# A change to a kernel

A Trainium2 kernel in raw Bass. Each change is traced through the code before it is run; then its result is given, and at the end why.

## The inputs

The reference program's inputs, by name, type and shape:

~~~text
x: float32 [3125, 256]
src: int32 [100000]
dst: int32 [100000]
edge_attr_32: float32 [100000, 32]
edge_type_3: int32 [100000]
L0_gnn_W_layer: float32 [256, 256]
L0_gnn_b_layer: float32 [256]
L0_gnn_w_a1: float32 [1, 256]
L0_gnn_b_a1: float32 [1]
L0_gnn_w_a2: float32 [1, 256]
L0_gnn_b_a2: float32 [1]
L0_ffn_attention_mask: float32 [8, 1, 1, 256]
L0_ffn_wr: float32 [256, 1]
L0_ffn_br: float32 [1]
L0_ffn_w1: float32 [256, 1024]
L0_ffn_b1: float32 [1024]
L0_ffn_w2: float32 [1024, 256]
L0_ffn_b2: float32 [256]
L1_gnn_weights: float32 [3, 3, 256, 256]
L1_gnn_roots: float32 [3, 256, 256]
L1_gnn_biases: float32 [3, 256]
L1_gnn_edge_w: float32 [32, 256]
L1_gnn_edge_b: float32 [256]
L1_ffn_Wr: float32 [256, 8]
L1_ffn_br: float32 [8]
L1_ffn_W1: float32 [8, 256, 512]
L1_ffn_b1: float32 [8, 512]
L1_ffn_W2: float32 [8, 512, 256]
L1_ffn_b2: float32 [8, 256]
L1_ffn_gamma: float32 [256]
L1_ffn_beta: float32 [256]
~~~

## The kernel

This version passes the check below. Parts that the changes do not touch are left out, as marked.

~~~python
import math
from contextlib import ExitStack
import concourse.bass as bass
from concourse import mybir
FP32 = mybir.dt.float32
BF16 = mybir.dt.bfloat16
FP16 = mybir.dt.float16
INT32 = mybir.dt.int32
ALU = mybir.AluOpType
ACT = mybir.ActivationFunctionType
X_AXIS = mybir.AxisListType.X
ds = bass.ds
P = 128
N = 3125
D = 256
# ... lines 16 to 19 left out
EP, EC = 125, 800
R = 3
F_ATTR = 32
# ... lines 23 to 25 left out
NE, FE = 8, 512
HID = 1024
BKT_A, BKT_B = NT, R * NT
def slots_tiles(buckets):
    return -(-((E + buckets * (P - 1)) // P) // 8) * 8
TA, TB = slots_tiles(BKT_A), slots_tiles(BKT_B)
QB = TB // 4
TURN = 8
# ... lines 34 to 43 stand in the diff
    ctx = ExitStack()
    with ctx:
        def sb(name, shape, dt=FP32):
            return ctx.enter_context(nc.sbuf_tensor(name, shape, dt))[:]
        sems = {}
        def S(name):
            if name not in sems:
                sems[name] = ctx.enter_context(nc.semaphore(name))
            return sems[name]
# ... lines 53 to 58 left out
        def landed_before(l, h):
            return (64 * turns_G(h) if h < 5 else 0) + l * 64 * ((TB // 4 - h + XG - 1) // XG)
        def fed_before(l, h):
            staged = 2 * 16 * (EC // 80) if h >= 4 else 0
            return staged + (0 if l is None else (16 * turns_A(h) if h < 4 else 0) + l * 16 * turns(h))
        def dram(name, shape, dt=FP32):
            return nc.dram_tensor(name, shape, dt, kind="Internal").ap()
        def due(value):
            return not isinstance(value, int) or value > 0
        class Steps:
            def __init__(self, eng, name):
                self.eng, self.name, self.n = eng, name, 0
            def did(self, ins):
                ins.then_inc(S(self.name), 1)
                self.n += 1
            def settle(self):
                self.eng.wait_ge(S(self.name), self.n)
            def run(self, ins):
                self.did(ins)
                self.settle()
        def looped(eng, n, body):
            body(0)
            with eng.Fori(1, n - 1) as i:
                body(i)
            body(n - 1)
        x_mem = sb("x_mem", [P, NT * D])
        x_sb = x_mem.rearrange("p (t d) -> p t d", d=D)
        xnt_mem = sb("xnt_mem", [P, NT * D + NT * HC])
# ... lines 87 to 89 left out
        acc_mem = sb("acc_mem", [P, (BKT_B + 1) * AC])
        acc = acc_mem.rearrange("p (w c) -> p w c", c=AC)
        sort_mem = sb("sort_mem", [P, 7 * EC])
        keyA, keyB = (sort_mem[:EP, k * EC // 2:(k + 1) * EC // 2].bitcast(BF16) for k in range(2))
        dstm, segp = (sort_mem[:EP, (1 + k) * EC:(2 + k) * EC] for k in range(2))
# ... lines 95 to 101 stand in the diff
            v = z_mem[:, lo:lo + n]
            return v if dt == FP32 else v.bitcast(dt)
        iota = sb("iota", [P, P])
        iota_col = sb("iota_col", [P, 1])
        iota_b = sb("iota_b", [P, P], BF16)
        ident = sb("ident", [P, P])
        ident_b = sb("ident_b", [P, P], BF16)
# ... lines 109 to 113 left out
        small = sb("small", [P, 512])
# ... lines 115 to 127 left out
        winge = acc_mem[:, o:o + TB]; o += TB
# ... lines 129 to 134 left out
        lone = acc_mem[:EP, o:o + 2 * 256].bitcast(FP16).rearrange("p (h k s) -> p h k s", h=2, k=4); o += 2 * 256
        lput = acc_mem[:EP, o:o + 2 * 512].bitcast(FP16).rearrange("p (h k v s) -> p h k v s", h=2, k=4, v=2); o += 2 * 512
        acc_end = (BKT_B + 1) * AC
        assert o <= acc_end, o
# ... lines 139 to 153 stand in the diff
        tone = xn_mem[:EP, o:o + 8 * TA // 2].bitcast(FP16).rearrange("p (h k t) -> p h k t", h=2, k=4)
# ... lines 155 to 198 left out
        real = small[:, 457:458]
        b1_sb = small[:, 460:468]
        br_sb = small[:, 468:469]
        low = z(0, P)
# ... lines 203 to 216 stand in the diff
        flat = sort_mem[:, 8 * D:16 * D].rearrange("p (h m d) -> p h m d", h=2, m=4)
        inv = small[:, 320:395]
        biased = z(5000, D)
        gate = small[:, 0:64]
# ... lines 221 to 232 left out
        BODIES = EC // 20
# ... lines 234 to 240 left out
        def _(sp):
# ... lines 242 to 262 left out
            def keep(i, quads=10):
                for j in range(quads):
                    h, turn = j % 5, 2 * i + j // 5
# ... lines 266 to 270 left out
            sp.wait_ge(S("addr_ready"), BODIES)
            for u in range(2):
                sp.wait_ge(S(f"edges_stored{u}"), BODIES // 2 * 16)
            def stage_edges(n):
                for u in range(4):
                    if due(n * 320):
                        sp.wait_ge(S(f"edges_put{u}"), n * 320)
                        sp.sem_inc(S("passed"), 1)
                    i = 4 * n + u
                    sp.dma_start(stB[:EP, u, :, :].rearrange("p c w -> p (c w)"),
# ... lines 281 to 289 stand in the diff
            for l in range(LAYERS):
# ... lines 291 to 297 left out
            recs = recB_d.rearrange("(p t) w -> p (t w)", p=P)
            for l in range(LAYERS):
# ... lines 300 to 305 left out
                        .then_inc(S("state_stored"), 16)
# ... lines 307 to 327 stand in the diff
            sp.dma_start(x_sb, x2_d.rearrange("(t p) d -> p t d", p=P)).then_inc(S("x2_moved"), 16)
# ... lines 329 to 356 left out
        def _(pool):
# ... lines 358 to 378 left out
            def gather_h(i, quads=10):
                for j in range(quads):
                    h, turn, Q = j % 5, 2 * i + j // 5, 10 * i + j
                    if due(turn * 16):
                        pool.wait_ge(S(f"kept{h}"), turn * 16)
# ... lines 384 to 386 left out
                    pool.sem_inc(S("passed_pool"), 1)
                    for k in range(4):
                        pool.indirect_dma_start(
                            out=pay[:, h, k, :], out_offset=None, in_=h_d,
# ... lines 391 to 397 stand in the diff
                for u in range(4):
                    pool.wait_ge(S(f"fed{4 + u}"), n * 32 + 32)
                    pool.sem_inc(S("passed_pool"), 1)
# ... lines 401 to 404 left out
            pool.wait_ge(S("filled"), 16 * (-(-(TB // 8) // 27)))
            looped(pool, BODIES // 4, scatter_edges)
            for l in range(LAYERS):
# ... lines 408 to 417 left out
                def gather_x(i, quads=TURN):
                    for h in range(quads):
# ... lines 420 to 424 left out
                        for k in range(4):
                            pool.indirect_dma_start(
                                out=xg[h % XG][:, k, :], out_offset=None, in_=x_d,
                                in_offset=bass.IndirectOffsetOnAxis(ap=reci[h][:, k, W_SRC:W_SRC + 1], axis=0))\
                                .then_inc(S(f"landed{h % XG}"), 16)
# ... lines 430 to 432 left out
        def _(act):
            a = nc.scalar
            attr = t["edge_attr_32"].rearrange("(p e) f -> p (e f)", e=EC)
            def sqrt_of_var(n):
                if due(n):
                    act.wait_ge(S("var_ready"), n)
# ... lines 439 to 445 stand in the diff
                nb = s["nb"]
                act.wait_ge(S("base_ready"), s["n"] + 1)
                for k in range(3):
                    act.dma_start(s["base_d"][k, :].rearrange("(k j b) -> j k b", j=100, b=nb),
                                  base_p[k][:100, :8 * nb].rearrange("j (k b) -> j k b", b=nb)).then_inc(S("base_stored"), 16)
                act.wait_ge(S("base_stored"), s["n"] * 48 + 48)
            def load_rows(i, h):
                if due(4 * i + 2 * h - 2):
# ... lines 454 to 473 stand in the diff
            store_base(SORT_B)
# ... lines 475 to 477 left out
            def put_values(Q, h):
# ... lines 479 to 481 left out
                for k in range(4):
                    c = ds(4 * Q + k, 1)
                    a.activation(lput[:, h, k, 0, :], lone[:, h, k, :], ACT.Copy, scale=dstm[:, c]).then_inc(S("values_put"), 1)
# ... lines 485 to 489 left out
            def stage_quad(Q, h, turn):
                if due(Q - 4):
                    act.wait_ge(S("v_ready"), Q - 4)
                if due(turn * 64):
                    act.wait_ge(S(f"landed{h}"), turn * 64)
                act.sem_inc(S("passed"), 1)
                a.activation(gidx[:, h, :], recA[:, ds(Q * 4, 4), 0], ACT.Copy).then_inc(S("act_stepG"), 1)
                a.activation(gseg[:, h, :], recA[:, ds(Q * 4, 4), 1], ACT.Copy).then_inc(S("act_stepG"), 1)
                act.wait_ge(S("act_stepG"), Q * 2 + 2)
                act.sem_inc(S("passed"), 1)
                act.sem_inc(S("gidx_staged"), 1)
            def gather_side(n):
                for u in range(2):
# ... lines 503 to 512 stand in the diff
                        for h in range(2):
# ... lines 514 to 530 stand in the diff
                act.wait_ge(S("oneh_turned"), Q + 1)
                if due(Q - 1):
                    act.wait_ge(S("am_ready"), Q - 1)
                a.activation(onet[:, h, :, :].rearrange("p k s -> p (k s)"), bank[h], ACT.Copy)\
                    .then_inc(S("onet_ready"), 1)
            def weigh(Q, h, n):
# ... lines 537 to 539 left out
                act.wait_ge(S(f"fed{h}"), fed_before(None, h) + n * 16 + 16)
# ... lines 541 to 597 left out
            for u in range(2):
                act.wait_ge(S(f"edges_stored{u}"), BODIES // 2 * 16)
# ... lines 600 to 604 left out
            act.dma_start(w_row, tok_d.broadcast_to([P, NP_])).then_inc(S("router_row"), 16)
            act.wait_ge(S("mod_w_loaded"), 48)
            hidden(0, ACT.Gelu_apprx_tanh)
            sqrt_of_var(3)
# ... lines 609 to 628 stand in the diff
                act.wait_ge(S("flushed_b"), l * TB + TB)
                a_flat = lambda tt, h: [
                    a.activation(flat[:, h, r, :], acc_mem[:, ds((tt + r * NT) * AC, D)], ACT.Copy,
                                 scale=inv[:, ds(tt + r * NT, 1)]) for r in range(R)
                ] + [a.activation(flat[:, h, 3, :], xn_mem[:, ds(tt * D, D)], ACT.Copy)]
                def flatten(tt, h):
                    if due(2 * tt - 2):
                        act.wait_ge(S("flat_turned"), l * 2 * NT + 2 * tt - 2)
                    act.sem_inc(S("passed"), 1)
# ... lines 638 to 654 left out
        def _(pe):
            m = nc.tensor
            pe.wait_ge(S("const_ready"), 1)
            def count(s):
                nb, cols, n_ = s["nb"], s["cols"], s["n"]
# ... lines 660 to 672 left out
                for half in range(2):
                    pe.wait_ge(S("rows_copied"), n_ * 2 + half + 1)
                    G = s["bodies"] * 2
                    for c in range(cols):
                        last = m.transpose(bank[2 + half][:nb, c * G:(c + 1) * G], prod[half][:G, c * nb:(c + 1) * nb],
# ... lines 678 to 682 left out
                for k in range(8):
                    last = m.transpose(bank[3][:100, k * nb:(k + 1) * nb] if k * nb + nb <= 512 else
# ... lines 685 to 818 left out
            def turn_all(n, ready):
                for tt in range(NT):
# ... lines 821 to 823 left out
                    for k in range(2):
                        last = m.transpose(bank[tt % 2][:, k * P:(k + 1) * P], xn[:, tt, k * P:(k + 1) * P], ident)
                    last.then_inc(S("xn_all"), 1)
            def two_products(n):
                def up(c, m_):
                    for j in range(8):
                        if due(c * 8 + j - 3):
                            pe.wait_ge(S("hid_ready"), n * 56 + c * 8 + j - 3)
                        for k in range(2):
                            last = m.matmul(bank[j % 4][:, :m_], w1_sb[:, k, j * P:(j + 1) * P], xt[:, k, ds(c * 512, m_)],
                                            start=(k == 0), stop=(k == 1))
                        last.then_inc(S("up_done"), 1)
                def down(c, h, m_):
                    pe.wait_ge(S("hid_ready"), n * 56 + c * 8 + 8)
                    for q in range(m_ // P):
                        if due(c * 4 + q - 3):
                            pe.wait_ge(S("tok_added"), n * NT + c * 4 + q - 3)
                        for j in range(8):
                            last = m.matmul(bank[4 + q][:, :D], hid_sb[:, h, j, q * P:(q + 1) * P], w2_sb[:, j, :],
# ... lines 843 to 858 left out
            m.transpose(bank[7][:NT, :P], tok_w, ident).then_inc(S("router_pe"), 1)
# ... lines 860 to 862 left out
            for l in range(LAYERS):
                if l == 0:
                    pe.wait_ge(S("edge_w_ready"), 1)
# ... lines 866 to 909 stand in the diff
                    pe.wait_ge(S("flat_ready"), l * NT + tt + 1)
                    if due(2 * tt - 2):
                        pe.wait_ge(S("turn_copied"), l * 2 * NT + 2 * tt - 2)
                    for b in range(2):
                        for r in range(4):
                            last = m.transpose(bank[2 * h + b][:, r * P:(r + 1) * P],
                                               flat[:, h, 2 * b + r // 2, (r % 2) * P:(r % 2 + 1) * P], ident)
                        last.then_inc(S("flat_turned"), 1)
                def apply(tt, h):
# ... lines 919 to 921 left out
                    o_ = bank[4 + h][:, :D]
                    for r in range(8):
                        last = m.matmul(o_, turned[:, h, r * P:(r + 1) * P], lw[:, l, r, :], start=(r == 0), stop=(r == 7))
# ... lines 925 to 939 left out
            for k in range(2):
                last = m.matmul(bank[6][0:1, 0:NE], small[:, 490 + k:491 + k], wr_sb[:, k, :], start=(k == 0), stop=(k == 1))
# ... lines 942 to 948 left out
        def _(dve):
# ... lines 950 to 973 left out
            def count(s):
# ... lines 975 to 990 left out
                G = s["bodies"] * 2
# ... lines 992 to 1027 left out
                st.run(v.tensor_tensor(base_p[2][:100, full], base_r[:100, full], base_p[1][:100, full], ALU.subtract))
                dve.sem_inc(S("base_ready"), 1)
                dve.wait_ge(S("win_summed"), n_ + 1)
# ... lines 1031 to 1038 stand in the diff
                    dve.wait_ge(S("ranked"), q + 1)
                    v.tensor_tensor(prod[k % 2][:, :10 * BKT_A], bank[k % 2][:EP, :10 * BKT_A],
                                    hot(SORT_A, k, q)[:EP], ALU.mult).then_inc(S("rank_masked"), 1)
# ... lines 1042 to 1046 left out
                v.tensor_scalar(slotf[:, ds(i * 40, 40)], slotg[:, :40], 0.0, None, ALU.add).then_inc(S("slots_kept"), 1)
# ... lines 1048 to 1054 left out
            def late_onehots(i):
                for k in range(4):
                    kr = hot_late(k)[:EP].rearrange("p (c b) -> p c b", b=BKT_B)
# ... lines 1058 to 1068 stand in the diff
                v.tensor_tensor(prodL[k % 2][:, :5 * BKT_B], bank[2 + k % 2][:EP, :5 * BKT_B],
                                hot_late(k)[:EP], ALU.mult).then_inc(S("rank_masked"), 1)
                dve.wait_ge(S("rank_masked"), GROUPS_A + q + 1)
# ... lines 1072 to 1081 stand in the diff
                v.tensor_copy(slot_i, slotgL).then_inc(S("slots_kept"), 1)
                dve.wait_ge(S("slots_kept"), kept + i * 3 + 1)
                v.tensor_single_scalar(row_i, slot_i, 127, ALU.bitwise_and).then_inc(S("slots_kept"), 1)
                v.tensor_single_scalar(slot_i, slot_i, 7, ALU.logical_shift_right).then_inc(S("slots_kept"), 1)
# ... lines 1086 to 1148 left out
            dve.sem_inc(S("htab_ready"), 1)
# ... lines 1150 to 1187 left out
                    dve.sem_inc(S("passed"), 1)
                v.tensor_reduce(vmax[:, ds(Q * 4, 4)], bank[h].rearrange("p (k e) -> p k e", k=4), X_AXIS, ALU.max)\
                    .then_inc(S("v_maxed"), 1)
            def select(Q, h, g_, turn):
# ... lines 1192 to 1195 left out
                for k in range(4):
                    last = v.tensor_scalar(vsel[:, h, k, :], iota, gseg[:, g_, k:k + 1], pay[:, g_, k, HC - 1:HC],
                                           ALU.is_equal, ALU.mult)
                last.then_inc(S("v_ready"), 1)
                v.tensor_scalar(recA[:, ds(Q * 4, 4), 0], pay[:, g_, :, HC - 1], 0.0, None, ALU.add).then_inc(S("a2_kept"), 1)
                if not (isinstance(Q, int) and Q == 0):
                    maxima(Q - 1, 1 - h)
            def gather_side(n):
# ... lines 1204 to 1210 stand in the diff
                    late_group(i, 1)
# ... lines 1212 to 1218 stand in the diff
            looped(dve, BODIES // 2, gather_side)
            select(5 * BODIES, 0, 0, BODIES)
            select(5 * BODIES + 1, 1, 1, BODIES)
# ... lines 1222 to 1228 left out
            for c, src in enumerate((ta1, tm)):
                st.run(v.tensor_copy(tbl[:, :, c, 0], src))
                st.run(v.tensor_tensor(src, src, tbl[:, :, c, 0], ALU.subtract))
# ... lines 1232 to 1248 stand in the diff
                v.tensor_tensor(seg1[:, h, :, :], iota.rearrange("p (a s) -> p a s", a=1).broadcast_to([P, 4, P]),
                                recA[:, ds(Q * 4, 4), 1:2].broadcast_to([P, 4, P]), ALU.is_equal)\
# ... lines 1251 to 1255 left out
            def logit_sum(Q, h):
                am = amv[:, h, 0:8].rearrange("p (k c) -> p k c", c=2)
                dve.wait_ge(S("am_read"), Q + 1)
                v.tensor_tensor(amv[:, h, 8:12], am[:, :, 0], recA[:, ds(Q * 4, 4), 0], ALU.add).then_inc(S("lin_step"), 1)
# ... lines 1260 to 1263 left out
            def logit_less(Q, h):
                am = amv[:, h, 0:8].rearrange("p (k c) -> p k c", c=2)
                dve.wait_ge(S("lin_step"), Q * 2 + 2)
                v.tensor_tensor(amv[:, h, 12:16], amv[:, h, 8:12], am[:, :, 1], ALU.subtract).then_inc(S("logit_ready"), 1)
# ... lines 1268 to 1272 left out
            def attend(i, quads=4):
                for h in range(quads):
                    Q = 4 * i + h
# ... lines 1276 to 1283 stand in the diff
                        onehot(Q + 3, (h + 3) % 4)
# ... lines 1285 to 1307 stand in the diff
            st.run(v.reciprocal(rs, rs))
            for tt in range(NT):
                st.did(v.scalar_tensor_tensor(x_sb[:, tt, :], acc[:, tt, :D], rs[:, tt:tt + 1], x_sb[:, tt, :],
                                              ALU.mult, ALU.add))
            st.settle()
            dve.sem_inc(S("x1_ready"), 1)
# ... lines 1314 to 1336 left out
            for tt in range(NT):
# ... lines 1338 to 1349 left out
                st.run(v.scalar_tensor_tensor(y, y, cf, xn[:, tt, :], ALU.mult, ALU.add))
                st.run(v.tensor_tensor(x_sb[:, tt, :], x_sb[:, tt, :], y, ALU.add))
# ... lines 1352 to 1371 stand in the diff
            for l in range(LAYERS):
                if l:
                    dve.wait_ge(S("flat_ready"), (l - 1) * NT + NT)
# ... lines 1375 to 1416 stand in the diff
                    st.run(v.reciprocal(inv, inv))
                dve.sem_inc(S("inv_ready"), 1)
# ... lines 1419 to 1472 left out
            G = lambda a_, b_: gate[0:1, a_:b_]
# ... lines 1474 to 1553 left out
~~~

## The check

Each version is built for the chip and then run in the instruction-level simulator with its race detector on. The run must end, and the outputs must be finite and agree with the reference within bounds. A version can fail by a data race, a semaphore race, a deadlock, NaN or inf, wrong values, a read of memory that it has not written, or a refusal by the build. The simulator fills memory that was never written with NaN and refuses most reads of bytes that still belong to an earlier tile.

## Change 1, to the kernel above

~~~diff
--- before.py
+++ after.py
@@ -34,10 +34,9 @@
 XG = 8
 assert TB // 4 % TURN == 6
 assert TA // 4 == EC // 4 + 2
-W_SRC, W_SEG = 50, 51
-RW = 52
+W_SRC, W_SEG = 32, 33
+RW = 34
 MID = N // 2
-KA = 3 * F_ATTR + 3
 HC = D + 2
 AC = D + 1
 def build(nc, t, out):
@@ -95,7 +94,7 @@
         itemB = sort_mem[:EP, 3 * EC:5 * EC].rearrange("p (c e) -> p c e", c=2)
         tileA = sort_mem[:EP, 5 * EC:6 * EC]
         addrB = sort_mem[:, 6 * EC:7 * EC].bitcast(INT32)
-        winpA, winpB = sb("winpA", [1, TA // 2], INT32), sb("winpB", [1, TB // 2], INT32)
+        winpA, winpB = sb("winpA", [1, TA // 4], INT32), sb("winpB", [1, TB // 4], INT32)
         z_mem = sb("z_mem", [P, 5500])
         def z(lo, n, dt=FP32):
             assert lo + n <= 5500
@@ -139,15 +138,16 @@
         held = xnt_mem[:, 0:BKT_A * EC // 2].bitcast(BF16)
         o = NT * D
         attr_in = xnt_mem[:EP, o:o + 2 * 640].rearrange("p (h c f) -> p h c f", h=2, f=F_ATTR); o += 2 * 640
-        attr_r = xnt_mem[:EP, o:o + 640].rearrange("p (c f) -> p c f", f=F_ATTR); o += 640
         erec_mem = xnt_mem[:EP, o:o + 40 * RW]; o += 40 * RW
-        erec, erecb = (m_.rearrange("p (h c w) -> p h c w", h=2, c=20) for m_ in (erec_mem, erec_mem.bitcast(BF16)))
+        erec = erec_mem.rearrange("p (h c w) -> p h c w", h=2, c=20)
         kringL = xnt_mem[:, o:o + 4 * 192].bitcast(BF16).rearrange("p (k c) -> p k c", k=4); o += 4 * 192
         prodL = [xnt_mem[:EP, o + k * 384:o + (k + 1) * 384] for k in range(2)]; o += 2 * 384
         slotgL = xnt_mem[:EP, o:o + 20]; o += 20
         slot_i, row_i = (xnt_mem[:EP, o + k * 20:o + (k + 1) * 20].bitcast(INT32) for k in range(2)); o += 40
         assert o <= NT * D + NT * HC
-        bank = [ctx.enter_context(nc.psum_tensor(f"bank{k}", [P, 512], FP32))[:] for k in range(8)]
+        banks = ctx.enter_context(nc.psum_tensor("banks", [P, 8 * 512], FP32))[:]
+        bank = [banks[:, 512 * k:512 * (k + 1)] for k in range(8)]
+        proj = banks[:, 0:2048].rearrange("p (k n) -> p k n", k=4)
         o = 0
         recA = xn_mem[:, o:o + 2 * TA].rearrange("p (t c) -> p t c", c=2); o += 2 * TA
         winA = xn_mem[:, o:o + TA]; o += TA
@@ -203,14 +203,20 @@
         w_turn = z(P, P)
         lw = xt_mem[:, 0:LAYERS * 8 * D].rearrange("p (l m d) -> p l m d", l=LAYERS, m=8)
         rec_mem = [x_mem[:, 16 * D + k * 4 * RW:16 * D + (k + 1) * 4 * RW] for k in range(TURN)]
-        rec, recb, reci = ([(m_ if dt == FP32 else m_.bitcast(dt)).rearrange("p (k w) -> p k w", k=4) for m_ in rec_mem]
-                           for dt in (FP32, BF16, INT32))
-        at = z(512, 512, BF16).rearrange("p (h n) -> p h n", h=2)
+        rec, reci = ([(m_ if dt == FP32 else m_.bitcast(dt)).rearrange("p (k w) -> p k w", k=4) for m_ in rec_mem]
+                     for dt in (FP32, INT32))
+        at = z(512, 256).rearrange("p (h n) -> p h n", h=2)
         oneh = z(1024, 1024).rearrange("p (h k s) -> p h k s", h=2, k=4)
         msg = z(2048, 8 * AC).rearrange("p (h k c) -> p h k c", h=2, k=4)
-        we = z(4104, 3 * 128, BF16).rearrange("p (m d) -> p m d", m=3)
-        we_f = z(4488, D)
-        we_r = z(4744, D)
+        we = z(4240, D)
+        wb = z(4496, 128, BF16)
+        one16 = z(4624, 64, BF16)
+        be_f = z(4688, D)
+        be_r = z(768, D)
+        attc = z(768, 256).rearrange("p (h n) -> p h n", h=2)
+        be_p = [z(256 + 128 * k, 128, BF16) for k in range(2)]
+        winB = sort_mem[0:1, 16 * D:16 * D + TB].bitcast(INT32)
+        winB4 = winB.rearrange("p (a b) -> p a b", b=4)
         xg = [m_[:, k * 4 * D:(k + 1) * 4 * D].rearrange("p (k d) -> p k d", k=4)
               for m_ in (sort_mem, x_mem) for k in range(4)]
         turned = sort_mem[:, 0:8 * D].rearrange("p (h n) -> p h n", h=2)
@@ -281,9 +287,9 @@
                                  edge_d[:, ds(i * 20 * RW, 20 * RW)]).then_inc(S(f"fed{4 + u}"), 16)
                     sp.dma_start(stB_i[:EP, u, :], addrB[:EP, ds(i * 20, 20)]).then_inc(S(f"fed{4 + u}"), 16)
             looped(sp, BODIES // 4, stage_edges)
-            for k in range(3):
-                sp.dma_start(we_f[32 * k:32 * k + 32, :], t["L1_gnn_edge_w"]).then_inc(S("edge_w_loaded"), 16)
-            sp.dma_start(we_f[96:99, :], t["L1_gnn_edge_b"].rearrange("(a d) -> a d", a=1).broadcast_to([3, D]))\
+            for k in range(4):
+                sp.dma_start(we[32 * k:32 * k + 32, :], t["L1_gnn_edge_w"]).then_inc(S("edge_w_loaded"), 16)
+            sp.dma_start(be_f, t["L1_gnn_edge_b"].rearrange("(a d) -> a d", a=1).broadcast_to([P, D]))\
                 .then_inc(S("edge_w_loaded"), 16)
             sp.wait_ge(S("x2_ready"), 1)
             sp.dma_start(x2_d.rearrange("(t p) d -> p t d", p=P), x_sb).then_inc(S("x2_moved"), 16)
@@ -307,21 +313,14 @@
                 if l == 0:
                     sp.wait_ge(S("edge_w_ready"), 1)
                     sp.wait_ge(S("x2_moved"), 16)
-                def feed(i, quads=TURN):
-                    for h in range(quads):
-                        Q = TURN * i + h
-                        if due(i):
-                            sp.wait_ge(S("rec_turned"), l * QB + Q - TURN + 1)
-                            sp.sem_inc(S("passed"), 1)
-                            sp.wait_ge(S(f"landed{h % XG}"), landed_before(l, h % XG) + (i * (TURN // XG) + h // XG) * 64
-                                       - (TURN // XG - 1) * 64)
-                            sp.sem_inc(S("passed"), 1)
-                            sp.wait_ge(S("seg_ready"), l * QB + Q - TURN + 1)
-                            sp.sem_inc(S("passed"), 1)
-                        sp.dma_start(rec[h].rearrange("p k w -> p (k w)"),
-                                     recs[:, ds(Q * 4 * RW, 4 * RW)]).then_inc(S(f"fed{h}"), 16)
-                looped(sp, TB // 4 // TURN, feed)
-                feed(TB // 4 // TURN, TB // 4 % TURN)
+                for Q in range(QB):
+                    h = Q % TURN
+                    if Q >= TURN:
+                        sp.wait_ge(S("attr_packed"), l * QB + Q - TURN + 1)
+                        sp.wait_ge(S(f"landed{h}"), landed_before(l, h) + Q // TURN * 64)
+                        sp.wait_ge(S("seg_ready"), l * QB + Q - TURN + 1)
+                    sp.dma_start(rec[h].rearrange("p k w -> p (k w)"),
+                                 recs[:, Q * 4 * RW:(Q + 1) * 4 * RW]).then_inc(S(f"fed{h}"), 16)
             sp.wait_ge(S("multiplied"), LAYERS * 2 * QB)
             sp.wait_ge(S("seg_ready"), LAYERS * QB)
             sp.wait_ge(S("rec_turned"), LAYERS * QB)
@@ -391,7 +390,6 @@
                             in_offset=bass.IndirectOffsetOnAxis(ap=gidx[:, h, k:k + 1], axis=0))\
                             .then_inc(S(f"landed{h}"), 16)
             pool.wait_ge(S("h_stored"), 16)
-            g.memset(erecb[:, :, :, 96:100], 1.0).then_inc(S("p_const"), 1)
             looped(pool, TA // 40, gather_h)
             gather_h(TA // 40, TA // 4 % 10)
             def scatter_edges(n):
@@ -439,7 +437,9 @@
                 a.activation(sd, sd, ACT.Sqrt).then_inc(S("std_ready"), 1)
             def load_attr(i, h):
                 if due(i - 1):
-                    act.wait_ge(S("attr_rest"), i - 1)
+                    act.wait_ge(S("attr_hi"), 3 * i - 3)
+                    if not isinstance(i, int):
+                        act.sem_inc(S("passed"), 1)
                 act.dma_start(attr_in[:, h, :, :].rearrange("p c f -> p (c f)"),
                               attr[:, ds(i * 640, 640)]).then_inc(S(f"attr_loaded{h}"), 16)
             def store_base(s):
@@ -454,20 +454,18 @@
                     act.wait_ge(S("ranked"), GROUPS_A + 4 * i + 2 * h - 2)
                 rows = baseB_d[:, ds((2 * i + h) * 10 * BKT_B, 10 * BKT_B)].rearrange("s (k c) -> s k c", k=2)
                 act.dma_start(kringL[EP:, 2 * h:2 * h + 2, :5 * BKT_B], rows).then_inc(S(f"row{h}"), 16)
-            def split_attr(i, h, n):
+            def make_records(i, h, n):
                 act.wait_ge(S(f"attr_loaded{h}"), n * 16 + 16)
                 if due(n):
                     act.wait_ge(S(f"edges_stored{h}"), n * 16)
-                a.activation(erecb[:, h, :, 0:32], attr_in[:, h, :, :], ACT.Copy).then_inc(S("attr_hi"), 1)
+                a.activation(erec[:, h, :, 0:F_ATTR], attr_in[:, h, :, :], ACT.Copy).then_inc(S("attr_hi"), 1)
                 a.activation(erec[:, h, :, W_SRC].bitcast(INT32), itemB[:, 0, ds(i * 20, 20)].bitcast(INT32), ACT.Copy)\
                     .then_inc(S("attr_hi"), 1)
                 a.activation(erec[:, h, :, W_SEG], itemB[:, 1, ds(i * 20, 20)], ACT.Copy).then_inc(S("attr_hi"), 1)
-            def split_middle(i, h):
-                act.wait_ge(S("attr_rest"), i + 1)
-                a.activation(erecb[:, h, :, 32:64], attr_r, ACT.Copy).then_inc(S("attr_mid"), 1)
             def store_edges(i, h):
-                act.wait_ge(S("attr_split"), i + 1)
                 act.wait_ge(S("attr_hi"), 3 * i + 3)
+                if not isinstance(i, int):
+                    act.sem_inc(S("passed"), 1)
                 act.dma_start(edge_d[:, ds(i * 20 * RW, 20 * RW)],
                               erec[:, h, :, :].rearrange("p c w -> p (c w)")).then_inc(S(f"edges_stored{h}"), 16)
             act.wait_ge(S("p_const"), 12)
@@ -503,10 +501,8 @@
                     i = 2 * n + u
                     first, last = isinstance(i, int) and i == 0, isinstance(i, int) and i == BODIES - 1
                     stage_quad(5 * i, 0, i)
-                    if not first:
-                        split_middle(i - 1, 1 - u)
-                        if not last:
-                            load_attr(i + 1, 1 - u)
+                    if not first and not last:
+                        load_attr(i + 1, 1 - u)
                     stage_quad(5 * i + 1, 1, i)
                     stage_quad(5 * i + 2, 2, i)
                     if not first:
@@ -514,17 +510,15 @@
                             load_rows(i, h)
                         store_edges(i - 1, 1 - u)
                     stage_quad(5 * i + 3, 3, i)
-                    split_attr(i, u, n)
+                    make_records(i, u, n)
                     stage_quad(5 * i + 4, 4, i)
             act.wait_ge(S("recA_made"), 4)
-            act.wait_ge(S("p_const"), 13)
             load_attr(0, 0)
             load_attr(1, 1)
             load_rows(0, 0)
             load_rows(0, 1)
             looped(act, BODIES // 2, gather_side)
             stage_quad(5 * BODIES, 0, BODIES)
-            split_middle(BODIES - 1, 1)
             stage_quad(5 * BODIES + 1, 1, BODIES)
             store_edges(BODIES - 1, 1)
             def turned_onehot(Q, h):
@@ -609,20 +603,29 @@
             for l in range(LAYERS):
                 def copy_attr(Q, h):
                     act.wait_ge(S("rec_turned"), l * QB + Q + 1)
-                    if due(2 * Q - 2):
-                        act.wait_ge(S("projected"), l * 2 * QB + 2 * Q - 2)
-                    a.activation(at[:KA, h, :], bank[h][:KA, 0:256].bitcast(BF16), ACT.Copy).then_inc(S("attr_ready"), 1)
+                    if due(Q - 1):
+                        act.wait_ge(S("projected"), l * QB + Q - 1)
+                    a.activation(at[:, h % 2, :], bank[4][:, h % 4 * P:(h % 4 + 1) * P], ACT.Copy).then_inc(S("attr_ready"), 1)
+                def pack_attr(Q, h, n):
+                    act.wait_ge(S(f"fed{h}"), fed_before(l, h) + n * 16 + 16)
+                    if due(Q - 1):
+                        act.wait_ge(S("rec_turned"), l * QB + Q - 1)
+                    a.activation(attc[:, h % 2, :].rearrange("p (k f) -> p k f", k=4), rec[h][:, :, 0:F_ATTR], ACT.Copy)                        .then_inc(S("attr_packed"), 1)
                 def relu_msg(i, quads=TURN):
                     for h in range(quads):
                         Q = TURN * i + h
-                        if quads == TURN or h + 2 < quads:
-                            copy_attr(Q + 2, h % 2)
                         for j in range(2):
                             act.wait_ge(S("multiplied"), l * 2 * QB + 2 * Q + j + 1)
                             mm = msg[:, h % 2, 2 * j:2 * j + 2, :D]
                             a.activation(mm, mm, ACT.Relu).then_inc(S("msg_ready"), 1)
-                copy_attr(0, 0)
-                copy_attr(1, 1)
+                        if quads == TURN or h + 2 < quads:
+                            copy_attr(Q + 2, h + 2)
+                        if quads == TURN or h + 3 < quads:
+                            pack_attr(Q + 3, (h + 3) % TURN, i + (h + 3) // TURN)
+                for q in range(3):
+                    pack_attr(q, q, 0)
+                    if q < 2:
+                        copy_attr(q, q)
                 looped(act, TB // 4 // TURN, relu_msg)
                 relu_msg(TB // 4 // TURN, TB // 4 % TURN)
                 act.wait_ge(S("inv_ready"), l + 1)
@@ -866,44 +869,41 @@
                     pe.wait_ge(S("tok_added"), NT)
                 else:
                     pe.wait_ge(S("updated"), (l - 1) * NT + NT)
-                def turn(Q, h, n):
-                    if due(Q - 1):
-                        pe.wait_ge(S("attr_ready"), l * QB + Q - 1)
-                    pe.wait_ge(S(f"fed{h}"), fed_before(l, h) + n * 16 + 16)
+                def turn(Q):
+                    if Q:
+                        pe.wait_ge(S("attr_ready"), l * QB + Q)
+                    pe.wait_ge(S("attr_packed"), l * QB + Q + 1)
+                    m.transpose(bank[4][:, Q % 4 * P:(Q % 4 + 1) * P], attc[:, Q % 2, :], ident).then_inc(S("rec_turned"), 1)
+                def project(Q):
+                    pe.wait_ge(S("attr_ready"), l * QB + Q + 1)
+                    if Q:
+                        pe.wait_ge(S("multiplied"), l * 2 * QB + 2 * Q)
                     for k in range(4):
-                        last = m.transpose(bank[h % 2][:KA, 0:256].bitcast(BF16)[:, k * P:(k + 1) * P],
-                                           recb[h][:, k, 0:KA], ident_b)
-                    last.then_inc(S("rec_turned"), 1)
-                def sums(Q, h):
+                        rows = slice(32 * k, 32 * k + 32)
+                        m.matmul(proj[:, k, :D], one16[rows, :], wb[rows, :], start=True, stop=False)
+                    for k in range(4):
+                        rows = slice(32 * k, 32 * k + 32)
+                        last = m.matmul(proj[:, k, :D], at[rows, Q % 2, :], we[rows, :], start=False, stop=True)
+                    last.then_inc(S("projected"), 1)
+                def sums(Q):
                     pe.wait_ge(S("seg_ready"), l * QB + Q + 1)
                     for k in range(4):
-                        pe.wait_ge(S("msg_ready"), l * 2 * QB + 2 * Q + k // 2 + 1)
-                        if due(Q * 4 + k - 3):
-                            pe.wait_ge(S("flushed_b"), l * TB + Q * 4 + k - 3)
-                        m.matmul(bank[4 + k][:, :AC], oneh[:, h, k, :], msg[:, h, k, :], start=True, stop=True)\
+                        tile = 4 * Q + k
+                        if k % 2 == 0:
+                            pe.wait_ge(S("msg_ready"), l * 2 * QB + 2 * Q + k // 2 + 1)
+                        if tile >= 3:
+                            pe.wait_ge(S("flushed_b"), l * TB + tile - 2)
+                        m.matmul(bank[5 + tile % 3][:, :AC], oneh[:, Q % 2, k, :], msg[:, Q % 2, k, :], start=True, stop=True)\
                             .then_inc(S("summed"), 1)
-                def edges(i, quads=TURN):
-                    for h in range(quads):
-                        Q = TURN * i + h
-                        pe.wait_ge(S("attr_ready"), l * QB + Q + 1)
-                        for j in range(2):
-                            if due(2 * Q + j - 1):
-                                pe.wait_ge(S("multiplied"), l * 2 * QB + 2 * Q + j - 1)
-                            for k in (2 * j, 2 * j + 1):
-                                o_ = bank[2 + j][:, (k % 2) * D:(k % 2 + 1) * D]
-                                m.matmul(o_, at[:KA, h % 2, k * P:(k + 1) * P], we[:KA, 0, :], start=True, stop=False)
-                                m.matmul(o_, at[:KA, h % 2, k * P:(k + 1) * P], we[:KA, 1, :], start=False, stop=False)
-                                last = m.matmul(o_, at[:KA, h % 2, k * P:(k + 1) * P], we[:KA, 2, :], start=False, stop=True)
-                            last.then_inc(S("projected"), 1)
-                        if quads == TURN or h + 2 < quads:
-                            turn(Q + 2, (h + 2) % TURN, i + (h + 2) // TURN)
-                        if not (isinstance(i, int) and Q == 0):
-                            sums(Q - 1, (h - 1) % 2)
-                turn(0, 0, 0)
-                turn(1, 1, 0)
-                looped(pe, TB // 4 // TURN, edges)
-                edges(TB // 4 // TURN, TB // 4 % TURN)
-                sums(TB // 4 - 1, 1)
+                turn(0)
+                turn(1)
+                for Q in range(QB):
+                    project(Q)
+                    if Q:
+                        sums(Q - 1)
+                    if Q + 2 < QB:
+                        turn(Q + 2)
+                sums(QB - 1)
                 pe.wait_ge(S("layer_w_loaded"), 16 * 13)
                 pe.wait_ge(S("flushed_b"), l * TB + TB)
                 def turn_flat(tt, h):
@@ -1031,8 +1031,12 @@
                 w = winbc
                 st.did(v.tensor_scalar(w[:, :512], bank[5][:, :], float(nb), None, ALU.min))
                 st.run(v.tensor_scalar(w[:, 512:T], bank[6][:, :T - 512], float(nb), None, ALU.min))
-                pair = w[0:1, :T].rearrange("p (a b) -> p a b", b=2)
-                st.run(v.scalar_tensor_tensor(s["winp"], pair[:, :, 1], nb + 1.0, pair[:, :, 0], ALU.mult, ALU.add))
+                four = w[0:1, :T].rearrange("p (a b) -> p a b", b=4)
+                upper = winge[0:1, :T // 4].bitcast(INT32)
+                st.did(v.scalar_tensor_tensor(s["winp"], four[:, :, 1], 128.0, four[:, :, 0], ALU.mult, ALU.add))
+                st.run(v.scalar_tensor_tensor(upper, four[:, :, 3], 128.0, four[:, :, 2], ALU.mult, ALU.add))
+                st.run(v.tensor_single_scalar(upper, upper, 14, ALU.logical_shift_left))
+                st.run(v.tensor_tensor(s["winp"], s["winp"], upper, ALU.bitwise_or))
             def rank_A(i):
                 for k in range(4):
                     q = i * 4 + k
@@ -1058,11 +1062,6 @@
                     io = iota_b[:EP, 0:BKT_B].rearrange("p (a b) -> p a b", a=1).broadcast_to([EP, 5, BKT_B])
                     ky = keyB[:, ds((i * 4 + k) * 5, 5)].rearrange("p (c a) -> p c a", a=1).broadcast_to([EP, 5, BKT_B])
                     v.tensor_tensor(kr, io, ky, ALU.is_equal).then_inc(S("onehot2"), 1)
-            def late_rest(i, h):
-                dve.wait_ge(S("attr_hi"), 3 * i + 1)
-                if due(i):
-                    dve.wait_ge(S("attr_split"), i)
-                v.tensor_tensor(attr_r, attr_in[:, h, :, :], erecb[:, h, :, 0:32], ALU.subtract).then_inc(S("attr_rest"), 1)
             def late_group(i, k):
                 q = i * 4 + k
                 dve.wait_ge(S("ranked"), GROUPS_A + q + 1)
@@ -1072,10 +1071,6 @@
                 v.tensor_reduce(slotgL[:, k * 5:(k + 1) * 5],
                                 prodL[k % 2][:, :5 * BKT_B].rearrange("p (c b) -> p c b", b=BKT_B),
                                 X_AXIS, ALU.add).then_inc(S("rank_summed"), 1)
-            def late_low(i, h):
-                dve.wait_ge(S("attr_mid"), i + 1)
-                v.tensor_tensor(erecb[:, h, :, 64:96], attr_r, erecb[:, h, :, 32:64], ALU.subtract)\
-                    .then_inc(S("attr_split"), 1)
             def late_address(i):
                 kept = SORT_A["bodies"]
                 dve.wait_ge(S("rank_summed"), GROUPS_A + i * 4 + 4)
@@ -1204,7 +1199,6 @@
                 for u in range(2):
                     i = 2 * n + u
                     select(5 * i, u, 0, i)
-                    late_rest(i, u)
                     late_onehots(i)
                     select(5 * i + 1, 1 - u, 1, i)
                     late_group(i, 0)
@@ -1212,7 +1206,6 @@
                     select(5 * i + 2, u, 2, i)
                     late_group(i, 2)
                     late_group(i, 3)
-                    late_low(i, u)
                     select(5 * i + 3, 1 - u, 3, i)
                     late_address(i)
                     select(5 * i + 4, u, 4, i)
@@ -1232,17 +1225,24 @@
                 st.run(v.tensor_copy(tbl[:, :, c, 1], src))
                 st.run(v.tensor_tensor(tbl[:, :, c, 2], src, tbl[:, :, c, 1], ALU.subtract))
             dve.sem_inc(S("tbl_ready"), 1)
-            def window_pair(Q, j, winp):
-                return dve.value_load(winp[0:1, ds(Q * 2 + j, 1)])
-            def flush(Q, k, pair, base, banks, summed, flushed, off):
-                w = pair % base if k % 2 == 0 else pair // base
+            def windows(Q, winp, base):
+                packed = dve.value_load(winp[0:1, ds(Q, 1)])
+                return [nc.s_assert_within((packed >> (7 * k)) & 127 if k else packed & 127, 0, base - 1,
+                                           skip_runtime_bounds_check_because="the windows are clamped to the spare one as they are packed") * AC
+                        for k in range(4)]
+            def offsets(Q):
+                return nc.values_load_multi_w_load_instructions(
+                    winB[0:1, 4 * Q:4 * Q + 4], [mybir.EngineType.DVE], min_val=0, max_val=BKT_B * AC,
+                    skip_runtime_bounds_check_because="the windows are clamped to the spare one as they are packed")[1]
+            def flush(Q, k, wins, bank_, summed, flushed, off):
                 if due(Q * 4 + k):
                     dve.wait_ge(flushed, off + Q * 4 + k)
-                dve.wait_ge(summed, off + Q * 4 + k + 1)
-                a_ = acc_mem[:, ds(w * AC, AC)]
-                v.tensor_tensor(a_, a_, bank[banks + k][:, :AC], ALU.add).then_inc(flushed, 1)
-            def flush_A(Q, k, pair):
-                flush(Q, k, pair, BKT_A + 1, 3, S("att_summed"), S("flushed"), 0)
+                if k % 2 == 0:
+                    dve.wait_ge(summed, off + Q * 4 + k + 2)
+                a_ = acc_mem[:, ds(wins[k], AC)]
+                v.tensor_tensor(a_, a_, bank_[:, :AC], ALU.add).then_inc(flushed, 1)
+            def flush_A(Q, k, wins):
+                flush(Q, k, wins, bank[3 + k], S("att_summed"), S("flushed"), 0)
             def onehot(Q, h):
                 if due(4 * Q - 12):
                     dve.wait_ge(S("att_summed"), 4 * Q - 12)
@@ -1276,8 +1276,8 @@
                     first = isinstance(i, int) and Q == 0
                     more = quads == 4 or h + 1 < quads
                     if not first:
-                        pair = window_pair(Q - 1, 0, winpA)
-                        flush_A(Q - 1, 0, pair)
+                        wins = windows(Q - 1, winpA, BKT_A + 1)
+                        flush_A(Q - 1, 0, wins)
                     if more:
                         logit_parts(Q + 1, (h + 1) % 2)
                     if quads == 4 and not (isinstance(i, int) and Q == TA // 16 * 4 - 1):
@@ -1285,23 +1285,22 @@
                     if more:
                         logit_sum(Q + 1, (h + 1) % 2)
                     if not first:
-                        flush_A(Q - 1, 1, pair)
+                        flush_A(Q - 1, 1, wins)
                     if more:
                         logit_leak(Q + 1, (h + 1) % 2)
-                    if not first:
-                        pair = window_pair(Q - 1, 1, winpA)
                     if more:
                         logit_less(Q + 1, (h + 1) % 2)
                     if not first:
-                        flush_A(Q - 1, 2, pair)
-                        flush_A(Q - 1, 3, pair)
+                        flush_A(Q - 1, 2, wins)
+                        flush_A(Q - 1, 3, wins)
             for q in range(3):
                 onehot(q, q)
             logit(0, 0)
             looped(dve, TA // 16, attend)
             attend(TA // 16, TA // 4 % 4)
+            wins = windows(TA // 4 - 1, winpA, BKT_A + 1)
             for k in range(4):
-                flush_A(TA // 4 - 1, k, window_pair(TA // 4 - 1, k // 2, winpA))
+                flush_A(TA // 4 - 1, k, wins)
             dve.wait_ge(S("flushed"), TA)
             st.run(v.tensor_scalar(rs, acc[:, 0:NT, D], 0.0, None, ALU.is_equal))
             st.run(v.tensor_tensor(rs, rs, acc[:, 0:NT, D], ALU.add))
@@ -1352,20 +1351,26 @@
                 norm_stats(x_sb, tt)
             st.settle()
             dve.sem_inc(S("x2_ready"), 1)
-            dve.wait_ge(S("edge_w_loaded"), 64)
-            st.run(v.tensor_copy(we[:KA, 0, :], we_f[:KA, :]))
-            st.run(v.tensor_tensor(we_r[:KA, :], we_f[:KA, :], we[:KA, 0, :], ALU.subtract))
-            st.run(v.tensor_copy(we[:KA, 1, :], we_r[:KA, :]))
-            st.run(v.tensor_tensor(we[:KA, 2, :], we_r[:KA, :], we[:KA, 1, :], ALU.subtract))
+            dve.wait_ge(S("edge_w_loaded"), 80)
+            st.did(v.memset(one16, 1.0))
+            st.run(v.tensor_copy(wb, be_f))
+            st.run(v.tensor_tensor(be_r, be_f, wb, ALU.subtract))
+            st.run(v.tensor_copy(be_p[0], be_r))
+            st.run(v.tensor_tensor(be_p[1], be_r, be_p[0], ALU.subtract))
+            row = small[:, 0:1].bitcast(INT32)
+            st.run(v.tensor_copy(row, iota_col))
+            st.run(v.tensor_single_scalar(row, row, 31, ALU.bitwise_and))
+            st.run(v.tensor_copy(small[:, 1:2], row))
+            for c in range(3):
+                st.run(v.tensor_scalar(small[:, 2 + c:3 + c], small[:, 1:2], float(c), None, ALU.is_equal))
+            st.run(v.tensor_scalar(wb, wb, small[:, 2:3], None, ALU.mult))
             for c in range(2):
-                msk = small[:, 0:1]
-                st.run(v.tensor_scalar(msk, iota_col, float(97 + c), None, ALU.is_equal))
-                st.run(v.tensor_scalar(we_r[:KA, :], we[:KA, 1 + c, :], msk[:KA], None, ALU.mult))
-                st.run(v.tensor_scalar(msk, iota_col, float(97 + c), None, ALU.not_equal))
-                st.run(v.scalar_tensor_tensor(we[:KA, 0, :], we[:KA, 0, :], msk[:KA], we_r[:KA, :], ALU.mult, ALU.add))
-            st.did(v.memset(we[96:KA, 1:3, :], 0.0))
+                st.run(v.scalar_tensor_tensor(wb, be_p[c], small[:, 3 + c:4 + c], wb, ALU.mult, ALU.add))
             st.did(v.memset(msg[:, :, :, D:AC], 1.0))
             dve.wait_ge(S("acc_zeroed"), 1)
+            for k in range(4):
+                st.run(v.tensor_scalar(winB4[:, :, k], winpB, 7 * k, 127, ALU.logical_shift_right, ALU.bitwise_and))
+            st.did(v.tensor_scalar(winB, winB, float(AC), None, ALU.mult))
             st.settle()
             dve.sem_inc(S("edge_w_ready"), 1)
             layer_norm(3, xn, "state_ready", stats_made=True, group=5)
@@ -1375,42 +1380,37 @@
                     st.did(v.memset(acc_mem[:, 38 * AC:], 0.0))
                     dve.wait_ge(S("acc_half"), l - 1 + 1)
                     st.settle()
-                def flush_B(Q, k, pair):
-                    flush(Q, k, pair, BKT_B + 1, 4, S("summed"), S("flushed_b"), l * TB)
-                def compare(Q, h, n):
-                    if due(4 * Q - 4):
-                        dve.wait_ge(S("summed"), l * TB + 4 * Q - 4)
-                    dve.wait_ge(S(f"fed{h}"), fed_before(l, h) + n * 16 + 16)
-                    v.tensor_tensor(oneh[:, h % 2, :, :], iota.rearrange("p (a s) -> p a s", a=1).broadcast_to([P, 4, P]),
+                def flush_B(Q, k, wins):
+                    flush(Q, k, wins, bank[5 + (4 * Q + k) % 3], S("summed"), S("flushed_b"), l * TB)
+                def compare(Q):
+                    h = Q % TURN
+                    dve.wait_ge(S(f"fed{h}"), fed_before(l, h) + Q // TURN * 16 + 16)
+                    v.tensor_tensor(oneh[:, Q % 2, :, :], iota.rearrange("p (a s) -> p a s", a=1).broadcast_to([P, 4, P]),
                                     rec[h][:, :, W_SEG:W_SEG + 1].broadcast_to([P, 4, P]), ALU.is_equal)\
                         .then_inc(S("seg_ready"), 1)
-                def multiply(Q, h, j, i):
-                    dve.wait_ge(S(f"landed{h % XG}"), landed_before(l, h % XG) + (i * (TURN // XG) + h // XG) * 64 + 64)
-                    dve.wait_ge(S("projected"), l * 2 * QB + 2 * Q + j + 1)
-                    if due(4 * Q - 4):
-                        dve.wait_ge(S("summed"), l * TB + 4 * Q - 4)
-                    v.tensor_tensor(msg[:, h % 2, 2 * j:2 * j + 2, :D], bank[2 + j].rearrange("p (k d) -> p k d", k=2),
-                                    xg[h % XG][:, 2 * j:2 * j + 2, :], ALU.mult).then_inc(S("multiplied"), 1)
-                def edges(i, quads=TURN):
-                    for h in range(quads):
-                        Q = TURN * i + h
-                        first = isinstance(i, int) and Q == 0
-                        multiply(Q, h, 0, i)
-                        if not first:
-                            pair = window_pair(Q - 1, 0, winpB)
-                            flush_B(Q - 1, 0, pair)
-                        multiply(Q, h, 1, i)
-                        if not first:
-                            flush_B(Q - 1, 1, pair)
-                        compare(Q, h, i)
-                        if not first:
-                            pair = window_pair(Q - 1, 1, winpB)
-                            flush_B(Q - 1, 2, pair)
-                            flush_B(Q - 1, 3, pair)
-                looped(dve, TB // 4 // TURN, edges)
-                edges(TB // 4 // TURN, TB // 4 % TURN)
+                def multiply(Q, j):
+                    h = Q % XG
+                    if j == 0:
+                        dve.wait_ge(S(f"landed{h}"), landed_before(l, h) + Q // XG * 64 + 64)
+                        if Q > 1:
+                            dve.wait_ge(S("summed"), l * TB + 4 * Q - 4)
+                        dve.wait_ge(S("projected"), l * QB + Q + 1)
+                    v.tensor_tensor(msg[:, Q % 2, 2 * j:2 * j + 2, :D], proj[:, 2 * j:2 * j + 2, :D],
+                                    xg[h][:, 2 * j:2 * j + 2, :], ALU.mult).then_inc(S("multiplied"), 1)
+                for Q in range(QB):
+                    multiply(Q, 0)
+                    multiply(Q, 1)
+                    if Q:
+                        wins = offsets(Q - 1)
+                        flush_B(Q - 1, 0, wins)
+                        flush_B(Q - 1, 1, wins)
+                    compare(Q)
+                    if Q:
+                        flush_B(Q - 1, 2, wins)
+                        flush_B(Q - 1, 3, wins)
+                wins = offsets(QB - 1)
                 for k in range(4):
-                    flush_B(TB // 4 - 1, k, window_pair(TB // 4 - 1, k // 2, winpB))
+                    flush_B(QB - 1, k, wins)
                 dve.wait_ge(S("flushed_b"), l * TB + TB)
                 if l == 0:
                     st.run(v.tensor_scalar(inv, acc[:, 0:BKT_B, D], 1.0, None, ALU.max))
~~~

### Trace

1. The hunks, in order.
 - Constants: `W_SRC, W_SEG = 32, 33`, `RW = 34`; `KA` goes.
 - `winpA`/`winpB` shrink to a quarter of the tile count.
 - `attr_r` and `erecb` go, so the arrays after `attr_in` in `xnt_mem` move down. PSUM becomes one tensor `banks` with views `bank` and `proj`.
 - New or moved views: `at`, `we`, `wb`, `one16`, `be_f`, `be_r`, `attc`, `be_p`, `winB`.
 - SP: `edge_w_loaded` now has five DMAs; `feed` is unrolled and waits on `attr_packed`.
 - Pool: the `erecb` memset (increment 13 of `p_const`) goes.
 - ACT: `make_records` replaces two splits; `load_attr` and `store_edges` wait on `attr_hi`; `p_const` 13 is no longer awaited; `pack_attr` is new.
 - PE: `turn`, `project`, `sums` are rewritten with banks 4, 0-3 and 5-7.
 - DVE: four windows per word, `flush` waits in pairs, edge bias preparation, `winB`, unrolled layer loop.

2. Sizes. NT = 25, so BKT_A = 25 and BKT_B = 75. With E = 125*800, TA = 808 and TB = 856; TA//4 = 202 agrees with the assert, and QB = 214 = 26*8 + 6. `xnt_mem` from 6400: `attr_in` to 7680, `erec` to 9040, `kringL` to 9808, `prodL` to 10576, then 60 more, below 12850. In `z_mem`: `at` 512-768, `attc` 768-1024, `oneh` 1024-2048, `msg` 2048-4104, `we` 4240-4496, `wb` to 4624, `one16` to 4688, `be_f` to 4944, `biased` from 5000. These do not overlap.

3. Window packing. Words 0 and 1 give at most 75*128+75 = 9675, exact in fp32. `upper` is shifted by 14 and OR-ed after `st.run`, which waits for all previous steps. Four 7-bit fields hold 75. `windows` extracts fields 0, 7, 14, 21. `winB` holds field*257; 75*257 = 19275, and 19275+257 = 19532 = 76*257, the width of `acc_mem`. In bounds.

4. Does `winB` survive? It occupies `sort_mem` 4096-4952. `xg` stops at 4096, `turned` at 2048, `flat` at 4096. It overlaps `addrB` (from 4800), read by the SP staging DMAs. Pool waits `fed{4 + u}` for each; DVE writes `winB` after `acc_zeroed`, whose producer is left out. No printed line shows a conflict.

5. Bias. `row & 31` yields masks for rows 0, 1, 2 of each 32-row group. `wb` becomes the high part in row 0 and the two remainders in rows 1 and 2. `one16[rows,:]` times `wb[rows,:]` adds all three. All dependent steps use `st.run`. The five DMAs give 80, the awaited count. `be_r` shares 768 with `attc`, but ACT packs only after `fed`, which SP issues after `edge_w_ready`. Correct.

6. Projection. The transpose of `attc` puts feature f of tile k on partition 32k+f, matching `at[rows]` and four copies in `we`. Row tile k writes only bank k, so the Trainium skill's rule (PSUM page) about different row tiles in one bank is kept. Each bank has one group, start=True on the bias and start=False next, with nothing else in that bank between. Bank reuse: `project(Q)` waits `multiplied` 2Q. Closed.

7. Bank 4: can ACT read while PE writes? `turn(Q)` waits `attr_ready` Q, so copy Q-1 is complete; copy Q waits `rec_turned` Q+1. Never together. `attc[Q%2]` is rewritten after `rec_turned` Q-1, `at[Q%2]` after `projected` Q-1: both reach the use two trips back. At the next layer, `updated` covers `bank[4 + h]`. The column `h % 4` with h up to 9 equals (Q+2)%4.

8. Deadlock by hand. ACT: pack0, copy0, pack1, copy1, pack2. PE: turn0, turn1 (`attr_ready` 1), project0, turn2 (`attr_ready` 2, `attr_packed` 3). DVE multiplies 0 and compares 0; ACT relus 0, copies 2, packs 3. PE project1, sums0: tile 3 waits `flushed_b` 1. DVE multiply 1, flush tile 0 needs `summed` 2, which tiles 0 and 1 give without a flush. Flush of tile 2 waits `summed` 4; tile 3 needed only tile 0. Middle, Q = 100: tiles 396-399 need flushes up to 397; DVE has given 396 before, and flush(99,0) gives 397 after `summed` 398, which needs only 395. Last trip: tail h+2<6, h+3<6 give exactly 214 copies and packs. No cycle.

9. Banks 5-7: tile t waits `flushed_b` t-2, so t-3 is flushed. `msg[Q%2]` waits `summed` 4Q-4, all of Q-2; `compare` follows that same wait. Good.

10. `feed`: Q = 8 waits `attr_packed` 1, `landed0` base+64, `seg_ready` 1, so ACT, Pool and DVE have read `rec[0]`. `fed` counts agree with Q//8*16+16.

11. Attention `flush_A(Q-1, 0)` now waits for two tiles. Does tile 1 need later DVE work? The PE and ACT lines are left out; the logits of Q-1 are complete before that flush, so no printed line makes a cycle.

12. `load_attr(i+1)` waits `attr_hi` 3i, three increments for each record batch up to i-1, the last reader of that half. `store_edges` waits 3i+3. `make_records` waits `edges_stored{h}` n*16. In `load_attr` and `store_edges` the dynamic waits before the DMA now have the `passed` step.

13. Removed wait. Pool waited `h_stored` 16, then did the memset; ACT waited `p_const` 13. ACT thereby knew that `h_d` was stored before `load_attr(0, 0)` wrote `xnt_mem` from 6400. Is the h table there? The size `NT * D + NT * HC` suggests it, but lines 87 to 89 are left out. Whether `recA_made` implies `h_stored` also lies in left-out lines. If it does not, a DMA write races with the store's read. This stays open; `held`, to 10000, also overlaps the moved `kringL`, and is finished if `recA_made` follows the A ranks.

14. Builder questions: 642 unrolled loads of four registers, and `values_load_multi_w_load_instructions` with one engine; the Trainium skill does not say whether registers suffice. `proj[:, 2j:2j+2, :D]` reads two PSUM banks; the skill's advanced details page allows several banks in one read. Matmul rows starting at 96 are allowed by its TensorE page.

15. Weighing: the rewritten pipeline's counts, banks and arithmetic all close. The one real doubt is the lost `h_stored` ordering, a possible data race resting on unseen lines; register use is second. The riskiest new access that does close is ACT's bank 4 copy beside PE's transposes, closed by `pe.wait_ge(S("attr_ready"), l * QB + Q)`. The forecast is a pass, with a data race as the alternative.

Verdict before the run: it passes the check (chance of passing: 62 in 100).

### Result

The version failed with a data race.

~~~text
RaceCondition: Single-core race (core 0)
WRITE(xnt_mem) without proper synchronization with prior op READ(xnt_mem) that updates h_stored to 16, but this WRITE only waited on h_stored >= 0. Both are SDMA packets (numbered per (queue, engine) ring, over the whole run, in the order their producers registered them): prior is packets on HWDGE queue of SP (qSPDynamicHW) engines 0,1,2,3,4,5,6,7,8,9,10,11,12,13,14,15 (#15 on engine 0); current is packets on HWDGE queue of Activation (qActDynamicHW) engines 0,1,2,3,4 (#7 on engine 0): different DMA queues, and nothing but a waited semaphore orders packets across queues. Remedy: wait the earli [cut]
Prior Instruction I-70 :  SP DMACopy wait:S[htab_ready]>=1 out=[dt.float32@h_d_set:[[258, 128], [33024, 25], [1, 258]]] in=[dt.float32@xnt_mem_set+6400:[[12850, 128], [258, 25], [1, 258]]] queue=qSPDynamicHW mode=Copy oob_is_err=True cce_op=AluOpType.bypass single_packet=False ant_dge_precooked=True  update:S[h_stored]+=16
Current Instruction I-6013 : ACT DMACopy wait:S[recA_made]>=4 out=[dt.float32@xnt_mem_set+6400:[[12850, 125], [1, 640]]] in=[dt.float32@in_edge_attr_32_set:[[25600, 125], [1, 640]]] queue=qActDynamicHW mode=Copy oob_is_err=True cce_op=AluOpType.bypass single_packet=False ant_dge_precooked=True  update:S[attr_loaded0]+=16
~~~

## Trying a fix

Step 13 left this open, and the run settles it: `recA_made` at 4 does not imply `h_stored` at 16. I-6013 is `load_attr(0, 0)` writing `xnt_mem` from 6400, where I-70 still reads the rows for `h_d`. Act needs its own wait on `h_stored`.

~~~diff
--- before.py
+++ after.py
@@ -514,4 +514,5 @@
                     stage_quad(5 * i + 4, 4, i)
             act.wait_ge(S("recA_made"), 4)
+            act.wait_ge(S("h_stored"), 16)
             load_attr(0, 0)
             load_attr(1, 1)
~~~

The wait puts both attribute loads, the row loads and the later Activation writes behind the store's read of 6400 to 12850. DVE writes there follow semaphores those produce, or likely others already closed. The store waits only for `htab_ready`, and Pool already awaits the same count of 16, so no cycle should form. The risk is a second fault hidden by this early stop, in the rewritten layer loop, its registers or the dropped waits. Chance of passing: 58 in 100.

The patched version passed the check.

The patched version passed, so the lost order was the fault the check met; it was not run on a chip. The one wait cures it and restores an order from before the change. It gives up only the overlap of the store with the ACT work after it. The forecast's "or likely others already closed" guesses at lines left out, and its "waits only for `htab_ready`" holds for the printed wait of I-70, since earlier SP lines are left out.

## Why change 1 failed

The DMA page of the Trainium skill and the message decide the case: nothing orders DMAs across the 16 engines, only the full increment of a completion semaphore means that all data has landed, and, as the message puts it, nothing but a waited semaphore orders packets across queues. The store and the load also sit on different queues, those of SP and Activation, so the order within one ring does not help either.

Before the change that order reached ACT through Pool: `pool.wait_ge(S("h_stored"), 16)` stood before the memset of `erecb`, whose increment ACT awaited. Pool's wait alone orders nothing on ACT. No printed line gives another order between the two DMAs, so on a chip late reads of the store could pick up edge attributes.

The trace in hindsight. The forecast was wrong. Step 13 found the exact place, left open whether the h table sits at 6400 and whether `recA_made` implies the store, and step 15 weighed that as a pass.

The printed code already leaned the other way. `attr_in` starts at `o = NT * D`, and the `NT * HC` columns from there on are the size of an h table. ACT had a separate wait for `p_const` 13, whose producer sat directly behind Pool's wait for `h_stored`. A removed chain with no printed substitute should have outweighed a hope about unseen lines.

Step 12 counted the reuse of the `attr_in` halves but not the first write against the previous owner of those bytes. No second fault showed: the patched version keeps the register loads doubted in step 14, and it passes.

To carry over. When a change removes an instruction together with the wait on its semaphore, list what the producing engine had waited for before it, and check that the former waiter still gets each of those orders that its later reads and writes rely on, by a DMA or by an engine instruction.
